# Mixture-of-experts results returned by an indirect scatter to token rows, then read back with plain block loads

A Trainium2 kernel in raw Bass, reviewed for correctness before it was run.

## The reference

~~~python
import numpy as np
import jax
import jax.numpy as jnp
def _softmax(x, axis=-1):
    return jax.nn.softmax(x, axis=axis)
def _gelu(x):
    return jax.nn.gelu(x, approximate=True)
def _silu(x):
    return jax.nn.silu(x)
def _sigmoid(x):
    return jax.nn.sigmoid(x)
def _layernorm(x, axis=-1, eps=1e-05):
    m = jnp.mean(x, axis=axis, keepdims=True)
    v = jnp.var(x, axis=axis, keepdims=True)
    return (x - m) / jnp.sqrt(v + eps)
def _scatter_add(tgt, idx, src, axis=0):
    return tgt.at[idx].add(src)
def _segment_sum(src, seg, n):
    return jax.ops.segment_sum(src, seg, n)
kernel_name = 'mk_prb_d1_jaxref_r8_70d9e1'
def setup_inputs(seed: int=0):
    np.random.seed(seed)
    _w = jnp.asarray
    def _L0_attn_setup():
        import jax, jax.numpy as jnp
        import numpy as np
        import math
        HID = 256
        HEADS = 16
        HEAD_DIM = HID // HEADS
        SEQ = 512
        BATCH = 1
        ROPE_THETA = 10000.0
        START_RATIO = 0.1
        RECENT_RATIO = 0.25
        def _rope_sin_cos(seq_len, dtype):
            theta = 1.0 / ROPE_THETA ** (jnp.arange(0, HEAD_DIM, 2, dtype=jnp.float32) / HEAD_DIM)
            sinusoid = jnp.arange(seq_len, dtype=jnp.float32)[:, None] * theta[None, :]
            return (jnp.sin(sinusoid).astype(dtype), jnp.cos(sinusoid).astype(dtype))
        def _apply_rope(x, sin, cos):
            x1, x2 = (x[..., 0::2], x[..., 1::2])
            return jnp.concatenate([x1 * cos - x2 * sin, x1 * sin + x2 * cos], axis=-1)
        key = jax.random.key(seed)
        ks = jax.random.split(key, 9)
        s = 0.02
        return {'hidden_states': jax.random.normal(ks[0], (BATCH, SEQ, HID), jnp.float32), 'Wq': jax.random.normal(ks[1], (HID, HID), jnp.float32) * s, 'bq': jnp.zeros((HID,), jnp.float32), 'Wk': jax.random.normal(ks[2], (HID, HID), jnp.float32) * s, 'bk': jnp.zeros((HID,), jnp.float32), 'Wv': jax.random.normal(ks[3], (HID, HID), jnp.float32) * s, 'bv': jnp.zeros((HID,), jnp.float32), 'Wo': jax.random.normal(ks[4], (HID, HID), jnp.float32) * s, 'bo': jnp.zeros((HID,), jnp.float32)}
    _L0_attn_in = _L0_attn_setup()
    def _L0_ffn_setup():
        import jax, jax.numpy as jnp
        import numpy as np
        B, S, H, I, E = (2, 256, 256, 176, 8)
        TOP_K = 2
        key = jax.random.key(seed)
        k0, k1, k2, k3, k4 = jax.random.split(key, 5)
        scale = float(np.sqrt(2.0 / (H + I)))
        return {'hidden_states': jax.random.normal(k0, (B, S, H), dtype=jnp.float32), 'router_w': jax.random.normal(k1, (E, H), dtype=jnp.float32) * H ** (-0.5), 'gate_w': jax.random.normal(k2, (E, I, H), dtype=jnp.float32) * scale, 'up_w': jax.random.normal(k3, (E, I, H), dtype=jnp.float32) * scale, 'down_w': jax.random.normal(k4, (E, H, I), dtype=jnp.float32) * scale}
    _L0_ffn_in = _L0_ffn_setup()
    _d = {'L0_attn_hidden_states': _L0_attn_in['hidden_states'], 'L0_attn_Wq': _L0_attn_in['Wq'], 'L0_attn_bq': _L0_attn_in['bq'], 'L0_attn_Wk': _L0_attn_in['Wk'], 'L0_attn_bk': _L0_attn_in['bk'], 'L0_attn_Wv': _L0_attn_in['Wv'], 'L0_attn_bv': _L0_attn_in['bv'], 'L0_attn_Wo': _L0_attn_in['Wo'], 'L0_attn_bo': _L0_attn_in['bo'], 'L0_ffn_router_w': _L0_ffn_in['router_w'], 'L0_ffn_gate_w': _L0_ffn_in['gate_w'], 'L0_ffn_up_w': _L0_ffn_in['up_w'], 'L0_ffn_down_w': _L0_ffn_in['down_w']}
    _x0 = _d['L0_attn_hidden_states']
    _d['L0_attn_hidden_states'] = jax.random.normal(jax.random.fold_in(jax.random.key(seed), 1), (1, 2048, 256), dtype=_x0.dtype)
    del _x0
    return _d
def reference(L0_attn_hidden_states, L0_attn_Wq, L0_attn_bq, L0_attn_Wk, L0_attn_bk, L0_attn_Wv, L0_attn_bv, L0_attn_Wo, L0_attn_bo, L0_ffn_router_w, L0_ffn_gate_w, L0_ffn_up_w, L0_ffn_down_w):
    def _L0_attn_ref(hidden_states, Wq, bq, Wk, bk, Wv, bv, Wo, bo):
        import jax, jax.numpy as jnp
        import numpy as np
        import math
        HID = 256
        HEADS = 16
        HEAD_DIM = HID // HEADS
        SEQ = 512
        BATCH = 1
        ROPE_THETA = 10000.0
        START_RATIO = 0.1
        RECENT_RATIO = 0.25
        def _rope_sin_cos(seq_len, dtype):
            theta = 1.0 / ROPE_THETA ** (jnp.arange(0, HEAD_DIM, 2, dtype=jnp.float32) / HEAD_DIM)
            sinusoid = jnp.arange(seq_len, dtype=jnp.float32)[:, None] * theta[None, :]
            return (jnp.sin(sinusoid).astype(dtype), jnp.cos(sinusoid).astype(dtype))
        def _apply_rope(x, sin, cos):
            x1, x2 = (x[..., 0::2], x[..., 1::2])
            return jnp.concatenate([x1 * cos - x2 * sin, x1 * sin + x2 * cos], axis=-1)
        b, s, _ = hidden_states.shape
        def proj(W, bias):
            y = jnp.einsum('bsd,ed->bse', hidden_states, W) + bias
            return y.reshape(b, s, HEADS, HEAD_DIM).transpose(0, 2, 1, 3)
        q = proj(Wq, bq)
        k = proj(Wk, bk)
        v = proj(Wv, bv)
        sin, cos = _rope_sin_cos(s, hidden_states.dtype)
        q = _apply_rope(q, sin, cos)
        k = _apply_rope(k, sin, cos)
        scale = 1.0 / math.sqrt(HEAD_DIM)
        scores = jnp.einsum('bhqd,bhkd->bhqk', q, k) * scale
        start_budget = math.ceil(START_RATIO * s)
        recent_budget = math.ceil(RECENT_RATIO * s)
        pos = np.arange(s)
        cam = jnp.asarray((pos < start_budget) | (pos >= s - recent_budget))
        neg = jnp.finfo(scores.dtype).min
        scores = jnp.where(cam[None, None, None, :], scores, neg)
        attn = jax.nn.softmax(scores, axis=-1)
        out = jnp.einsum('bhqk,bhkd->bhqd', attn, v)
        out = out.transpose(0, 2, 1, 3).reshape(b, s, HID)
        return jnp.einsum('bsd,ed->bse', out, Wo) + bo
    def _L0_ffn_ref(hidden_states, router_w, gate_w, up_w, down_w):
        import jax, jax.numpy as jnp
        import numpy as np
        B, S, H, I, E = (2, 256, 256, 176, 8)
        TOP_K = 2
        b, s, h = hidden_states.shape
        e = router_w.shape[0]
        x = hidden_states.reshape(-1, h)
        logits = jnp.einsum('th,eh->te', x, router_w)
        top_vals, top_idx = jax.lax.top_k(logits, TOP_K)
        top_w = jax.nn.softmax(top_vals, axis=-1)
        expert = top_idx[:, 0]
        weight = top_w[:, 0]
        gate = jnp.einsum('th,eih->eti', x, gate_w)
        up = jnp.einsum('th,eih->eti', x, up_w)
        act = jax.nn.silu(gate) * up
        out_e = jnp.einsum('eti,ehi->eth', act, down_w)
        combine = jax.nn.one_hot(expert, e, dtype=x.dtype) * weight[:, None]
        out = jnp.einsum('eth,te->th', out_e, combine)
        return out.reshape(b, s, h)
    x = L0_attn_hidden_states
    xn = _layernorm(x, axis=-1)
    x = x + _L0_attn_ref(xn, L0_attn_Wq, L0_attn_bq, L0_attn_Wk, L0_attn_bk, L0_attn_Wv, L0_attn_bv, L0_attn_Wo, L0_attn_bo) + _L0_ffn_ref(xn, L0_ffn_router_w, L0_ffn_gate_w, L0_ffn_up_w, L0_ffn_down_w)
    return x
_drawn_inputs = setup_inputs
def setup_inputs(seed=0):
    import zlib
    import numpy as np
    out = dict(_drawn_inputs(seed))
    spreads = {'L0_attn_bq': (0.0, 0.8),
     'L0_attn_bk': (0.0, 0.8),
     'L0_attn_bv': (0.0, 0.28),
     'L0_attn_bo': (0.0, 0.1)}
    factors = {'L0_attn_Wq': 8.0, 'L0_attn_Wk': 8.0, 'L0_attn_Wv': 8.0}
    for name, (base, spread) in spreads.items():
        noise = np.random.default_rng([zlib.crc32(name.encode()), seed]).standard_normal(out[name].shape)
        drawn = base * np.exp(spread * noise) if base else spread * noise
        out[name] = jnp.asarray(drawn.astype(out[name].dtype))
    for name, factor in factors.items():
        out[name] = (out[name] * factor).astype(out[name].dtype)
    return out
~~~

## The kernel before

This version passed the check below.

Parts that the change does not touch are left out, as marked.

~~~python
from contextlib import ExitStack
import concourse.bass as bass
from concourse import mybir
ALU = mybir.AluOpType
ACT = mybir.ActivationFunctionType
AX = mybir.AxisListType
F32 = mybir.dt.float32
BF16 = mybir.dt.bfloat16
F16 = mybir.dt.float16
I32 = mybir.dt.int32
U32 = mybir.dt.uint32
P = 128
S, HID, HEADS = 2048, 256, 16
DH = HID // HEADS
NT = S // P
HC = HID // P
START = -(-S // 10)
RECENT = S // 4
NK = START + RECENT
E, I = 8, 176
IH = I // 2
EPS = 1e-5
SCALE = DH ** -0.5
NSLOT = NT + E - 1
QB = 512
NQB = S // QB
CHUNKS = [(0, P, 0), (P, START - P, 1)] + [
    (START + P * j, P, (S - RECENT) // P + j) for j in range(RECENT // P)]
NCH = len(CHUNKS)
KR = 6 * DH
KM = KR + 2
UNITS = NCH * NQB
RING = 3
VW = 32
CW = 32
LOADS = 6 * 16
NWIDE = 512
NTAIL = NK - NWIDE
ORDER = ("SMSMSNSMP" + "MNSSMSMP" + "NSSMSMNSP" + "SMMSSNSP" + "TMSSMNSSMSMP" + "SNSMSMSNP")
ORDER_14 = ("SMSMSNSMP" + "MNSSMSMP" + "NSSMSMNSP" + "SSTSSP" + "SSSSP" + "SSSSSP")
assert (ORDER.count("S"), ORDER.count("M"), ORDER.count("N"), ORDER.count("P")) == (UNITS, NT, NT // 2, NCH)
assert [ORDER_14.count(c) for c in "SMNTP"] == [UNITS, NT // 2, NT // 4, 1, NCH]
ROUNDS = (HEADS - 4) // RING
XR = 4
EARLY_MAX = 6 * 512
EARLY_TILES = [(0, t) for t in range(NT)] + [(1, t) for t in range(NT // 2)]
TURN_AT = 19
EARLY_AT = {7 + n: (None, n) for n in range(7)}
EARLY_AT.update({14 + n: (7 + 2 * n, 8 + 2 * n) for n in range(7)})
EARLY_AT.update({21: (None, 21), NSLOT: (22, None), NSLOT + 1: (23, None)})
assert sorted(n for pair in EARLY_AT.values() for n in pair if n is not None) == list(range(len(EARLY_TILES)))
C_ID, C_TRI, C_ONE, C_CNT = 0, P, 2 * P, 3 * P
C_REV = C_CNT + NT
C_SLOT = C_REV + E
C_END = C_SLOT + NSLOT
def layer(nc, x_d, wqk_d, wv_d, wo_d, bqk_d, bvo_d, rt_d, gu_d, dn_d, tab_d, const_d,
          q_dram, k_dram, o_dram, sum_dram, recip_dram, sorted_dram, y_dram, out_d):
    with ExitStack() as ctx:
        def sb(name, shape, dt=F32):
            return ctx.enter_context(nc.sbuf_tensor(name, shape, dt))
        def sem(name):
            return ctx.enter_context(nc.semaphore(name))
        x_sb = sb("x_sb", [P, NT, HID])
        xn = sb("xn", [P, NT, HID])
        y_tok = xn
        xnT = sb("xnT", [P, HC, S])
        attnT = xnT
# ... lines 68 to 104 left out
        hot, upto, later, row_e, mine = (sb(n, [P, E * NT]) for n in ("hot", "upto", "later", "row_e", "mine"))
        by_expert = [ap[:].rearrange("p (e t) -> p e t", e=E) for ap in (hot, row_e, mine)]
        by_token = [ap[:].rearrange("p (e t) -> p t e", e=E) for ap in (hot, row_e, mine)]
        tk = {n: sb("tk_" + n, [P, NT]) for n in
              ("top", "second", "gap", "ratio", "denom", "weight", "row")}
        before_me = o_st[2][:, 0:P]
        filled, tiles = (sb(n, [P, E], U32) for n in ("filled", "tiles"))
        tiles_upto = sb("tiles_upto", [P, 1 + E])
        first_row = sb("first_row", [P, E])
        past = sb("past", [P, NSLOT, E - 1])
        expert_f = sb("expert_f", [P, NSLOT])
        expert = sb("expert", [P, NSLOT], I32)
        row_of = sb("row_of", [P, NT], U32)
        row_lane, row_slot = (sb(n, [P, NT], U32) for n in ("row_lane", "row_slot"))
        row_lane_f = sb("row_lane_f", [P, NT])
        token_id = sb("token_id", [P, NT], I32)
        token_of = sb("token_of", [P, NSLOT], U32)
        ys = [sb(f"ys{n}", [P, HID]) for n in range(XR)]
        temps = probs[:, :, :].rearrange("p r n -> p (r n)")
        xsT, th, ga, hid, hidT = [], [], [], [], []
        at = 0
        for n in range(2):
            for group, rows, size in ((xsT, P, HC * P), (th, P, I), (ga, P, I), (hid, P, I)):
                group.append(temps[0:rows, at:at + size])
                at += size
            hidT.append(temps[0:IH, at:at + 2 * P] if n == 0 else hidT_1[:])
            at += 2 * P if n == 0 else 0
        logits_T = o_st[0]
        xs = [o_st[n // 2][:, HID * (n % 2):HID * (n % 2) + HID] for n in range(XR)]
        last_recip = o_st[1]
        xn_dram = sorted_dram[0:S, :]
# ... lines 136 to 142 left out
        ps = ctx.enter_context(nc.psum_tensor("ps", [P, 8 * 512], F32))
        def bank(n):
            return ps[:, 512 * n:512 * n + 512]
        def wide_count(h, t):
            return h * NT + (t - len(EARLY_TILES))
        def tail_count(h, pair):
            return h * (NT // 2) + (pair - len(EARLY_TILES) // 2)
        turned_neg = ps[0:2 * NT, 2048 - P // 2:2048].bitcast(BF16)
        turn_bank = 4 + (TURN_AT + 1) % 2
        early_turned_neg = ps[0:2 * NT, 512 * turn_bank + 512 - P // 2:512 * turn_bank + 512].bitcast(BF16)
        slot_sums = bank(1)[:, 2 * NT * E:2 * NT * E + NSLOT]
        ident, tri, ones = (const[:, c:c + P] for c in (C_ID, C_TRI, C_ONE))
        x_in = [sem(f"x_in{g}") for g in range(4)]
# ... lines 156 to 164 left out
        logits_ready, logits_read = sem("logits_ready"), sem("logits_read")
        logits_T_ready, logits_T_copied = sem("logits_T_ready"), sem("logits_T_copied")
        hot_ready, rank_ready = sem("hot_ready"), sem("rank_ready")
        upto_ready, rank_read = sem("upto_ready"), sem("rank_read")
        gap_ready, ratio_ready, route_ready = sem("gap_ready"), sem("ratio_ready"), sem("route_ready")
        proj_ready, proj_read, cos_ready, sin_ready = (
            sem(n) for n in ("proj_ready", "proj_read", "cos_ready", "sin_ready"))
        turned_ready, hi_ready, rest_ready, mid_ready, lo_ready = (
            sem(n) for n in ("turned_ready", "hi_ready", "rest_ready", "mid_ready", "lo_ready"))
        parts_stored = [sem(f"parts_stored{n}") for n in range(2)]
        v_in_psum, v_read = sem("v_in_psum"), sem("v_read")
        ones_ready, id16_ready, iota_ready = sem("ones_ready"), sem("id16_ready"), sem("iota_ready")
        lane_ready, slot_ready, slots_summed, token_ready = (
            sem(n) for n in ("lane_ready", "slot_ready", "slots_summed", "token_ready"))
        xn_stored, residual_ready, expert_ready = sem("xn_stored"), sem("residual_ready"), sem("expert_ready")
        xs_in = [sem(f"xs_in{n}") for n in range(XR)]
        ys_stored = [sem(f"ys_stored{n}") for n in range(XR)]
        xs_turned, xsT_ready, gu_done, tanh_done, half_done, hid_done = (
            sem(n) for n in ("xs_turned", "xsT_ready", "gu_done", "tanh_done", "half_done", "hid_done"))
        hid_turned, hidT_ready, down_done, ys_ready = (
            sem(n) for n in ("hid_turned", "hidT_ready", "down_done", "ys_ready"))
        gathered = sem("gathered")
        qk_loaded, v_loaded = sem("qk_loaded"), sem("v_loaded")
        q_late = [sem(f"q_late{b}") for b in range(1, NQB)]
        max_scored, max_reduced = sem("max_scored"), sem("max_reduced")
        wide_scored, wide_reduced, tail_scored, tail_reduced, max_joined = (
            sem(n) for n in ("wide_scored", "wide_reduced", "tail_scored", "tail_reduced", "max_joined"))
        neg_hi, neg_ready, neg_turned, neg_copied, neg_loaded = (
            sem(n) for n in ("neg_hi", "neg_ready", "neg_turned", "neg_copied", "neg_loaded"))
        scored, exp_done, pv_done, o_copied, o_stored = (
            sem(n) for n in ("scored", "exp_done", "pv_done", "o_copied", "o_stored"))
        attn_in = [sem(f"attn_in{n}") for n in range(3)]
        last_in = [sem(f"last_in{b}") for b in range(NQB)]
        last_inverted = sem("last_inverted")
# ... lines 199 to 202 left out
        PROJ = [(0, 0, START, 0), (0, S - RECENT, RECENT, START)] + [
            (1, QB * b, QB, QB * b) for b in range(NQB)]
        NPROJ = len(PROJ)
        LAST = NPROJ - 1
# ... lines 207 to 209 left out
        V_ORDER = (0, 1, 4, 5, 2, 3)
# ... lines 211 to 217 left out
        def _(sp):
# ... lines 219 to 231 left out
            def store_part(u, part):
                is_q, t0, n, c0 = PROJ[u]
                sp.wait_ge((hi_ready, mid_ready, lo_ready)[part], u + 1)
                dst = (q_dram if is_q else k_dram)[part, :, c0:c0 + n].rearrange("(p two) n -> p two n", two=2)
                sp.dma_start(dst, parts[:, u % 2, part, :, 0:n]).then_inc(parts_stored[u % 2], 16)
# ... lines 237 to 248 left out
            def load_q(h, slot, part, c0=0, c1=S, done=qk_loaded):
                row, times = ((0, 3), (3, 2), (5, 1))[part]
                sp.dma_start(q_op[slot][DH * row:DH * (row + times), c0:c1],
                             q_dram[part:part + 1, bass.ds(h * DH, DH), c0:c1].rearrange("a d n -> d a n"
                                                                                     ).broadcast_to([DH, times, c1 - c0])
                             ).then_inc(done, 16)
            def load_k(h, slot, part):
                row, parts_of = ((0, 3), (3, 2), (5, 1))[part]
                sp.dma_start(k_op[slot][DH * row:DH * (row + parts_of), :],
                             k_dram[0:parts_of, bass.ds(h * DH, DH), :].rearrange("c d n -> d c n")
                             ).then_inc(qk_loaded, 16)
            def load_head(h, slot):
                for part in range(3):
                    load_q(h, slot, part)
                    load_k(h, slot, part)
            def store_ys(t):
                sp.wait_ge(ys_ready, t + 1)
                sp.dma_start(y_dram[t * P:t * P + P, :], ys[t % XR][:]).then_inc(ys_stored[t % XR], 16)
            def load_q_block(b, done):
                for part in range(3):
                    load_q(0, 0, part, QB * b, QB * b + QB, done)
            for u, part in ((0, 1), (0, 2), (1, 0), (1, 1), (1, 2)):
                store_part(u, part)
            STORE_AT = {2: ((2, 0),), 3: ((2, 1), (2, 2)), 5: ((3, 0),), 6: ((3, 1), (3, 2)), 7: ((4, 0),),
                        8: ((4, 1),), 9: ((4, 2),), 12: ((LAST, 0),), 13: ((LAST, 1), (LAST, 2))}
            for s in range(2, NSLOT):
                store_ys(s - 2)
                for u, part in STORE_AT.get(s, ()):
                    store_part(u, part)
                if s == 2:
                    for n in range(2):
                        sp.wait_ge(parts_stored[n], 48)
                    for part in range(3):
                        load_k(0, 0, part)
                if s == 4:
                    sp.wait_ge(parts_stored[0], 2 * 48)
                    load_q_block(0, qk_loaded)
                if s == 7:
                    sp.wait_ge(parts_stored[1], 2 * 48)
# ... lines 288 to 301 left out
            def store_o(h, slot):
                sp.wait_ge(o_copied, h + 1)
                sp.dma_start(sum_dram[bass.ds(h, 1), :].rearrange("a (b n) -> (a b) n", b=NQB),
                             o_st[slot][DH:P:VW, :]).then_inc(sum_stored, 16)
                for b in range(NQB):
                    sp.dma_start(o_dram[bass.ds(h * DH, DH), QB * b:QB * b + QB],
                                 o_st[slot][VW * b:VW * b + DH, :]).then_inc(o_stored, 16)
                sp.wait_ge(sum_stored, (h + 1) * 16)
                sp.dma_start(sum_c[:, slot, :], sum_dram[bass.ds(h, 1), :].rearrange("a (p f) -> (a p) f", p=P)
                             ).then_inc(sum_in, 16)
            def store_recip(h, slot):
                sp.wait_ge(recip_done, h + 1)
                sp.dma_start(recip_dram[bass.ds(h, 1), :].rearrange("a (p f) -> (a p) f", p=P),
                             recip_c[:, slot, :]).then_inc(recip_stored, 16)
            def head_step(h, k, first=False, load=True, turn=True):
# ... lines 317 to 323 left out
                    load_neg(h + 1, (k + 1) % RING)
                if not first:
                    store_recip(h - 1, (k - 1) % RING)
            def load_attn(h0, h1, done):
                m, p0, p1 = h0 * DH // P, h0 * DH % P, (h1 - 1) * DH % P + DH
                sp.wait_ge(o_stored, 16 * NQB * h1)
                sp.dma_start(attnT[p0:p1, m, :], o_dram[h0 * DH:h1 * DH, :]).then_inc(done, 16)
                sp.wait_ge(recip_stored, 16 * h1)
                for h in range(h0, h1):
                    sp.dma_start(recips[h * DH % P:h * DH % P + DH, m, :],
                                 recip_dram[h:h + 1, :].broadcast_to([DH, S])).then_inc(done, 16)
            load_neg(0, 0)
            for t in range(NSLOT - 2, NSLOT):
                store_ys(t)
            head_step(0, 0, first=True)
            head_step(1, 1)
            with sp.Fori(0, ROUNDS) as i:
                for j in range(RING):
                    head_step(i * RING + 2 + j, (2 + j) % RING)
            head_step(14, 2, load=False)
            load_attn(0, HEADS // 2, attn_in[0])
            load_attn(HEADS // 2, HEADS - 2, attn_in[1])
            head_step(15, 0, load=False, turn=False)
            load_attn(HEADS - 2, HEADS - 1, attn_in[2])
            sp.wait_ge(o_copied, HEADS)
            for b in range(NQB):
                sp.dma_start(attnT[P - DH:P, HC - 1, QB * b:QB * b + QB],
                             o_st[0][VW * b:VW * b + DH, :]).then_inc(last_in[b], 16)
            sp.wait_ge(last_inverted, 1)
# ... lines 353 to 356 left out
            for pair in range(NT // 2):
                sp.wait_ge(out_ready, pair + 1)
                sp.dma_start(ov[:, 2 * pair:2 * pair + 2, :], x_sb[:, 2 * pair:2 * pair + 2, :]
                             ).then_inc(out_stored, 16)
            sp.wait_ge(out_stored, 16 * (NT // 2))
        @block.gpsimd
        def _(pool):
            for n in range(RING):
                pool.memset(k_op[n][KR:KM, :], 1.0).then_inc(ones_ready, 1)
                pool.wait_ge(ones_ready, n + 1)
            pool.iota(lane, [[1, P]], base=0, channel_multiplier=0).then_inc(iota_ready, 1)
            pool.wait_ge(iota_ready, 1)
            pool.iota(token_id[:], [[P, NT]], base=0, channel_multiplier=1).then_inc(iota_ready, 1)
            pool.wait_ge(iota_ready, 2)
            pool.tensor_copy(lane16, lane).then_inc(iota_ready, 1)
            pool.wait_ge(iota_ready, 3)
            pool.memset(v_all[:], 1.0).then_inc(ones_ready, 1)
            pool.wait_ge(ones_ready, RING + 1)
            def gather(t):
                if t >= XR:
                    pool.wait_ge(xs_turned, t - XR + 1)
                pool.indirect_dma_start(
                    out=xs[t % XR], out_offset=None, in_=xn_dram,
                    in_offset=bass.IndirectOffsetOnAxis(ap=token_of[:, t:t + 1], axis=0)
                ).then_inc(xs_in[t % XR], 16)
            def copy_v(h, slot):
                pool.tensor_copy(v_op[slot][:], v_all[:, bass.ds(h * (NCH * VW), NCH * VW)]
                                 ).then_inc(v_loaded, 1)
            pool.wait_ge(xn_stored, 16 * 4)
            pool.wait_ge(token_ready, 1)
            for t in range(NSLOT):
                gather(t)
                if t == 6:
                    pool.wait_ge(v_read, NCH)
                    for h in range(RING):
                        copy_v(h, h)
            pool.wait_ge(route_ready, 1)
            pool.wait_ge(lo_ready, NPROJ)
            for n in range(XR):
                pool.wait_ge(ys_stored[n], 16 * len(range(n, NSLOT, XR)))
            pool.wait_ge(wv_in, 32)
            def gather_result(t):
                pool.indirect_dma_start(
                    out=y_tok[:, t, :], out_offset=None, in_=y_dram,
                    in_offset=bass.IndirectOffsetOnAxis(ap=row_of[:, t:t + 1], axis=0)
                ).then_inc(gathered, 16)
                pool.tensor_tensor(x_sb[:, t, :], x_sb[:, t, :], bvo[:, HID:2 * HID], ALU.add
                                   ).then_inc(residual_ready, 1)
            for h in range(RING, HEADS):
                pool.wait_ge(pv_done, (h - 2) * NCH)
                copy_v(h, h % RING)
                for t in range(2 * (h - RING), min(2 * (h - RING) + 2, NT)):
                    gather_result(t)
        @block.tensor
        def _(pe):
            def turn_pair(pair):
                b = pair % 4
                if pair >= 4:
                    pe.wait_ge(xnT_ready, pair - 3)
                if pair % 2 == 0 or pair == NT // 2 - 1:
                    pe.wait_ge(xn_ready, pair // 2 + 1)
                else:
                    pe.wait_ge(xn_on_act, pair // 2 + 1)
                for m in range(HC):
                    for j in range(2):
# ... lines 422 to 427 left out
            def project_v(c):
                rows, tile = CHUNKS[c][1:]
                for m in range(HC):
                    ins = pe.matmul(v_bank(c), xnT[:, m, P * tile:P * tile + rows],
                                    wv[:, HID * m:HID * m + HID], start=m == 0, stop=m == HC - 1)
                ins.then_inc(v_in_psum, 1)
# ... lines 434 to 480 left out
            for c in V_ORDER[4:]:
                project_v(c)
            pe.wait_ge(slot_ready, 1)
            for t in range(NT):
                pe.wait_ge(lane_ready, t + 1)
                ins = pe.matmul(slot_sums, at_lane[:, t, :], token_in_slot[:, t, :],
                                start=t == 0, stop=t == NT - 1)
            ins.then_inc(slots_summed, 1)
            for u in (2, 3):
                project(u)
            def turn_rows(t):
                slot = t % XR
                pe.wait_ge(xs_in[slot], (t // XR + 1) * 16)
                if t > 0:
                    pe.wait_ge(xsT_ready, t)
# ... lines 496 to 511 left out
            def down(t, b, free=True):
                e = expert_of.pop(t)
                pe.wait_ge(hidT_ready, t + 1)
                if free:
                    pe.wait_ge(ys_ready, t - 1)
                else:
                    pe.wait_ge(v_read, (2, 6)[t])
# ... lines 519 to 564 left out
            def expert_step(s):
# ... lines 566 to 574 left out
                if s == TURN_AT:
                    pe.wait_ge(ys_ready, s - 2)
                    turn_neg(0, 0, early_turned_neg)
                if s in PROJECT_IN:
# ... lines 579 to 586 left out
                if s == min(EARLY_AT):
                    pe.wait_ge(qk_loaded, LOADS)
                    pe.wait_ge(proj_read, 2 * NPROJ)
                if after is not None:
                    early_max_tile(after)
                if 1 <= s <= NSLOT:
                    turn_hidden(s - 1, (s + 1) % 2)
            PROJECT_IN = {0: (4, 1), 1: (LAST, 0), 2: (LAST, 1)}
# ... lines 595 to 615 left out
            def head_step(h, k, first=False, rest_of_next=True, start_after=True):
                u = j = pair = p = 0
                for what in ORDER if start_after or not rest_of_next else ORDER_14:
                    if what == "S":
                        c, b = divmod(u, NQB)
                        c0, rows, _ = CHUNKS[c]
                        if first and u == 0:
                            pe.wait_ge(ys_ready, NSLOT)
                        if first and u == RING - 1:
                            pe.wait_ge(max_reduced, len(EARLY_TILES))
                        if not (first and u < RING):
                            pe.wait_ge(exp_done, h * UNITS + u - (RING - 1))
# ... lines 628 to 683 left out
        def _(dve):
# ... lines 685 to 690 left out
            def moments(g):
# ... lines 692 to 701 left out
                dve.tensor_scalar(var[:, 4 * g:4 * g + 4], mv[:, 4 * g:4 * g + 4, 1], EPS, None,
                                  ALU.add).then_inc(var_ready, 1)
            def normalize(g):
                dve.wait_ge(std_ready, g + 1)
# ... lines 706 to 764 left out
            step(dve.tensor_tensor_scan(te["count"][:].rearrange("p t e -> p (t e)"), same_token[:],
                                        te["best"][:].rearrange("p t e -> p (t e)"), 0.0, ALU.mult, ALU.add))
            settle()
            dve.scalar_tensor_tensor(by_token[0], te["count"][:], 1.0, te["best"][:], ALU.is_equal, ALU.mult
                                     ).then_inc(hot_ready, 1)
            dve.wait_ge(hot_ready, 1)
            dve.tensor_tensor_scan(upto[:], later[:], hot[:], 0.0, ALU.mult, ALU.add).then_inc(upto_ready, 1)
            dve.tensor_copy(by_block("logit"), logits).then_inc(logits_read, 1)
            step(dve.tensor_scalar(te["gone"][:], by_token[0], -3.0e38, None, ALU.mult))
            settle()
            dve.wait_ge(logits_read, 1)
            step(dve.tensor_tensor(te["rest"][:], te["logit"][:], te["gone"][:], ALU.add))
            def route():
                dve.wait_ge(rank_ready, 1)
                total = bank(1)[:, NT * E:2 * NT * E].rearrange("p (e t) -> p e t", e=E)[:, :, NT - 1:NT]
                step(dve.tensor_scalar(filled[:].rearrange("p (e a) -> p e a", a=1), total, float(P - 1), None,
                                       ALU.add))
                settle()
                step(dve.tensor_scalar(tiles[:], filled[:], P.bit_length() - 1, None, ALU.logical_shift_right))
                settle()
                step(dve.tensor_tensor_scan(tiles_upto[:, 1:1 + E], ones[:, 0:E], tiles[:], 0.0,
                                            ALU.mult, ALU.add))
                settle()
                step(dve.tensor_scalar(first_row[:], tiles_upto[:, 0:E], float(P), None, ALU.mult))
                settle()
                dve.tensor_tensor(by_expert[1], bank(1)[:, 0:NT * E].rearrange("p (e t) -> p e t", e=E),
                                  first_row[:].rearrange("p (e a) -> p e a", a=1).broadcast_to([P, E, NT]),
                                  ALU.add).then_inc(rank_read, 1)
                dve.wait_ge(rank_read, 1)
                step(dve.tensor_tensor(mine[:], row_e[:], hot[:], ALU.mult))
                settle()
                step(dve.tensor_reduce(tk["row"][:], by_token[2], AX.X, ALU.add))
                settle()
                dve.tensor_copy(row_of[:], tk["row"][:]).then_inc(route_ready, 1)
            def slot_of_tokens():
                dve.wait_ge(route_ready, 1)
                step(dve.tensor_scalar(row_slot[:], row_of[:], 7, None, ALU.logical_shift_right))
                step(dve.tensor_scalar(row_lane[:], row_of[:], P - 1, None, ALU.bitwise_and))
                settle()
                def over_slots(ap):
                    return ap.rearrange("p (t a) -> p t a", a=1).broadcast_to([P, NT, NSLOT])
                step(dve.tensor_copy(row_lane_f[:], row_lane[:]))
                step(dve.tensor_tensor(
                    in_slot, const[:, C_SLOT:C_SLOT + NSLOT].rearrange("p (a s) -> p a s", a=1
                                                                       ).broadcast_to([P, NT, NSLOT]),
                    over_slots(row_slot[:]), ALU.is_equal))
                dve.wait_ge(iota_ready, 3)
                settle()
                dve.tensor_tensor(token_in_slot, in_slot, over_slots(token_id[:]), ALU.mult
                                  ).then_inc(slot_ready, 1)
                for t in range(NT):
                    dve.tensor_scalar(at_lane[:, t, :], lane16, row_lane_f[:, t:t + 1], None, ALU.is_equal
                                      ).then_inc(lane_ready, 1)
            def second_best():
                step(dve.tensor_reduce(tk["second"][:], te["rest"][:], AX.X, ALU.max))
                settle()
                dve.tensor_tensor(tk["gap"][:], tk["second"][:], tk["top"][:], ALU.subtract
                                  ).then_inc(gap_ready, 1)
            def copy_token_of():
                dve.wait_ge(slots_summed, 1)
                dve.tensor_copy(token_of[:], slot_sums).then_inc(token_ready, 1)
            def experts():
                ends = tiles_upto[:, 1:E].rearrange("p (a e) -> p a e", a=1)
                step(dve.tensor_tensor(
                    past[:], ends.broadcast_to([P, NSLOT, E - 1]),
                    const[:, C_SLOT:C_SLOT + NSLOT].rearrange("p (s a) -> p s a", a=1
                                                              ).broadcast_to([P, NSLOT, E - 1]), ALU.is_le))
                settle()
                step(dve.tensor_reduce(expert_f[:], past[:], AX.X, ALU.add))
                settle()
                dve.tensor_copy(expert[:], expert_f[:]).then_inc(expert_ready, 1)
            def weights():
                dve.wait_ge(ratio_ready, 1)
                step(dve.tensor_scalar(tk["denom"][:], tk["ratio"][:], 1.0, None, ALU.add))
                settle()
                step(dve.reciprocal(tk["weight"][:], tk["denom"][:]))
# ... lines 841 to 846 left out
            def lowest(u):
                n = PROJ[u][2]
                dve.wait_ge(mid_ready, u + 1)
                dve.tensor_tensor(parts[:, u % 2, 2, :, 0:n], rot_of(u, 1), parts[:, u % 2, 1, :, 0:n],
                                  ALU.subtract).then_inc(lo_ready, 1)
            v_view = v_all[:].rearrange("p (h c w) -> p h c w", h=HEADS, c=NCH)
            def add_bv(n):
                c = V_ORDER[n]
                rows = CHUNKS[c][1]
                dve.wait_ge(v_in_psum, n // 2 * 2 + 2)
                dve.tensor_tensor(v_view[0:rows, :, c, 0:DH], v_bank(c).rearrange("p (h d) -> p h d", h=HEADS),
                                  bvo[0:rows, 0:HID].rearrange("p (h d) -> p h d", h=HEADS),
                                  ALU.add).then_inc(v_read, 1)
            route()
            slot_of_tokens()
# ... lines 862 to 874 left out
            def early_reduce_tile(n):
                h, t = EARLY_TILES[n]
                dve.wait_ge(max_scored, n + 1)
                dve.tensor_reduce(mx[:, h, t:t + 1], ps[:, EARLY_MAX:EARLY_MAX + NK], AX.X, ALU.max
                                  ).then_inc(max_reduced, 1)
            def reduce_pair(h, pair, slot):
                for t in (2 * pair, 2 * pair + 1):
                    dve.wait_ge(wide_scored, wide_count(h, t) + 1)
                    dve.tensor_reduce(mx[:, slot, t:t + 1], bank(t % 2)[:, 0:NWIDE], AX.X, ALU.max
                                      ).then_inc(wide_reduced, 1)
                dve.wait_ge(tail_scored, tail_count(h, pair) + 1)
                dve.tensor_reduce(mx_tail[:, slot, 2 * pair:2 * pair + 2],
                                  bank(2)[:, 0:2 * NTAIL].rearrange("p (t n) -> p t n", t=2), AX.X, ALU.max
                                  ).then_inc(tail_reduced, 1)
            def join(h, slot):
# ... lines 890 to 993 left out
            head_step(14, 2, start_after=False)
            def divide(m, p0, p1, b, done=None):
                rows = slice(p0, p1)
                cols = slice(QB * b, QB * b + QB)
                ins = dve.tensor_tensor(attnT[rows, m, cols], attnT[rows, m, cols], recips[rows, m, cols],
                                        ALU.mult)
                if done is not None:
                    ins.then_inc(done, 1)
            dve.wait_ge(attn_in[0], 16 * (1 + HEADS // 2))
            for b in range(NQB):
                divide(0, 0, P, b, attn_ready)
            dve.wait_ge(residual_ready, NT)
            dve.wait_ge(gathered, 16 * NT)
            for t in range(NT):
                dve.scalar_tensor_tensor(x_sb[:, t, :], y_tok[:, t, :], tk["weight"][:, t:t + 1],
                                         x_sb[:, t, :], ALU.mult, ALU.add).then_inc(y_added, 1)
            invert(14, 2)
            dve.wait_ge(attn_in[1], 16 * (1 + HEADS // 2 - 2))
            for b in range(NQB):
                divide(1, 0, P - 2 * DH, b)
            dve.wait_ge(o_copied, HEADS)
            dve.wait_ge(o_stored, 16 * NQB * (HEADS - 2))
            dve.reciprocal(last_recip[:], o_st[0][:]).then_inc(last_inverted, 1)
            dve.wait_ge(attn_in[2], 32)
            for b in range(NQB):
# ... lines 1019 to 1021 left out
            for pair in range(NT // 2):
                dve.wait_ge(out_proj, pair + 1)
                both = x_sb[:, 2 * pair:2 * pair + 2, :].rearrange("p t d -> p (t d)")
                dve.tensor_tensor(both, bank(pair), both, ALU.add).then_inc(out_ready, 1)
        @block.scalar
        def _(act):
# ... lines 1028 to 1041 left out
            def biased(u, odd):
# ... lines 1043 to 1047 left out
                if u >= 4:
                    act.wait_ge(lo_ready, u - 3)
                act.activation(rot[u % 4][:, 1 + 2 * odd, 0:n], proj_bank(u, odd), ACT.Identity,
                               bias=bqk[:, col:col + 1], scale=1.0).then_inc(proj_read, 1)
# ... lines 1052 to 1084 left out
            BIASED_IN = {0: (4, 1), 2: (LAST, 0), 3: (LAST, 1)}
            HIGH_IN = {2: 2, 5: 3, 7: 4, 12: LAST}
            MID_IN = {1: 1, 3: 2, 6: 3, 8: 4, 13: LAST}
            def expert_step(s):
# ... lines 1089 to 1100 left out
                if s >= 2:
                    slot = (s - 2) % XR
                    act.wait_ge(down_done, s - 1)
                    if s - 2 >= XR:
                        act.wait_ge(ys_stored[slot], (s - 2) // XR * 16)
                    act.copy(ys[slot][:], bank(4 + b)[:, 0:HID]).then_inc(ys_ready, 1)
                if 1 <= s <= NSLOT:
                    copy_hidden(s - 1)
# ... lines 1109 to 1131 left out
            def head_step(h, k, first=False):
                for u in range(UNITS):
# ... lines 1134 to 1137 left out
                    act.wait_ge(scored, h * UNITS + u + 1)
                    act.activation(prob[c][0:rows, QB * b:QB * b + QB], bank(4 + u % RING)[0:rows, :],
                                   ACT.Exp, scale=SCALE).then_inc(exp_done, 1)
                    if u == NQB - 1 and not first:
# ... lines 1142 to 1150 left out
def _tables():
    import numpy as np
    f = np.float32
    theta = f(1.0) / np.power(f(10000.0), np.arange(0, DH, 2, dtype=f) / f(DH))
    angle = np.arange(S, dtype=f)[:, None] * theta[None, :]
    sin, cos = np.sin(angle).T, np.cos(angle).T
    tab = np.stack([np.tile(cos, (P // (DH // 2), 1)), np.tile(sin, (P // (DH // 2), 1))], axis=1)
# ... lines 1158 to 1165 left out
def kernel(L0_attn_hidden_states, L0_attn_Wq, L0_attn_bq, L0_attn_Wk, L0_attn_bk, L0_attn_Wv, L0_attn_bv,
# ... lines 1167 to 1176 left out
    wk, wq, bk, bq = (np.asarray(a) for a in (L0_attn_Wk, L0_attn_Wq, L0_attn_bk, L0_attn_bq))
    gate_up = np.concatenate([np.asarray(L0_ffn_gate_w), np.asarray(L0_ffn_up_w)], axis=1)
    gate_up = gate_up.transpose(0, 2, 1).reshape(E, HC, P, 2 * I).transpose(2, 0, 1, 3).reshape(P, -1)
    down = np.asarray(L0_ffn_down_w).transpose(0, 2, 1).reshape(E, 2, IH, HID).transpose(2, 0, 1, 3)
    tab, const = _tables()
    arrays = {
        "x": np.asarray(L0_attn_hidden_states).reshape(S, HID),
        "wqk": np.concatenate([turned(wk[split]), turned(wq[split])], axis=1),
        "wv": turned(L0_attn_Wv),
        "wo": turned(L0_attn_Wo),
        "bqk": np.concatenate([column(bk[split]), column(bq[split])], axis=1),
        "bvo": np.concatenate([np.asarray(L0_attn_bv), np.asarray(L0_attn_bo)]).reshape(1, 2 * HID),
        "rt": np.pad(turned(L0_ffn_router_w).reshape(P, HC, E), ((0, 0), (0, 0), (0, VW - E))).reshape(P, -1),
        "gu": gate_up,
        "dn": down.reshape(IH, -1),
        "tab": tab,
        "const": const,
    }
    arrays = {n + "_in": np.ascontiguousarray(a) for n, a in arrays.items()}
    nc = bacc.Bacc("TRN2", target_bir_lowering=False, num_devices=1)
    ins = [nc.dram_tensor(n, a.shape, F32, kind="ExternalInput").ap() for n, a in arrays.items()]
    scratch = [nc.dram_tensor(n, shape, dt, kind="Internal").ap() for n, shape, dt in (
        ("q_parts", (3, HID, S), BF16), ("k_parts", (3, HID, NK), BF16),
        ("attn_out", (HID, S), F32), ("softmax_sums", (HEADS, S), F32),
        ("softmax_recips", (HEADS, S), F32), ("sorted_rows", (NSLOT * P, HID), F32),
        ("sorted_results", (NSLOT * P, HID), F32))]
    out = nc.dram_tensor("out", (S, HID), F32, kind="ExternalOutput").ap()
    layer(nc, *ins, *scratch, out)
    res = run_bass_kernel_spmd(nc, [arrays], core_ids=[0])
    return res.results[0]["out"].reshape(1, S, HID)
~~~

## The change

The expert phase used to store each slot's result in sorted order and gather it back per token with sixteen indirect DMAs. This version has GpSimd scatter each finished slot straight to its token's row of a DRAM buffer, so that four large sequential loads on the sync queue can bring the results back. Token ids are numbered from 1, so an empty lane, which sums to 0, lands in a spare row 0 that nobody reads. Scatters follow the input gathers by `LAG = 8` slots, and the loads are placed around the first two attention heads.

~~~diff
--- before.py
+++ after.py
@@ -41,8 +41,9 @@
 assert (ORDER.count("S"), ORDER.count("M"), ORDER.count("N"), ORDER.count("P")) == (UNITS, NT, NT // 2, NCH)
 assert [ORDER_14.count(c) for c in "SMNTP"] == [UNITS, NT // 2, NT // 4, 1, NCH]
 ROUNDS = (HEADS - 4) // RING
 XR = 4
+LAG = 8
 EARLY_MAX = 6 * 512
 EARLY_TILES = [(0, t) for t in range(NT)] + [(1, t) for t in range(NT // 2)]
 TURN_AT = 19
 EARLY_AT = {7 + n: (None, n) for n in range(7)}
@@ -117,9 +118,9 @@
         row_of = sb("row_of", [P, NT], U32)
         row_lane, row_slot = (sb(n, [P, NT], U32) for n in ("row_lane", "row_slot"))
         row_lane_f = sb("row_lane_f", [P, NT])
         token_id = sb("token_id", [P, NT], I32)
-        token_of = sb("token_of", [P, NSLOT], U32)
+        token_of, result_row = (sb(n, [P, NSLOT], U32) for n in ("token_of", "result_row"))
         ys = [sb(f"ys{n}", [P, HID]) for n in range(XR)]
         temps = probs[:, :, :].rearrange("p r n -> p (r n)")
         xsT, th, ga, hid, hidT = [], [], [], [], []
         at = 0
@@ -173,18 +174,18 @@
             sem(n) for n in ("turned_ready", "hi_ready", "rest_ready", "mid_ready", "lo_ready"))
         parts_stored = [sem(f"parts_stored{n}") for n in range(2)]
         v_in_psum, v_read = sem("v_in_psum"), sem("v_read")
         ones_ready, id16_ready, iota_ready = sem("ones_ready"), sem("id16_ready"), sem("iota_ready")
-        lane_ready, slot_ready, slots_summed, token_ready = (
-            sem(n) for n in ("lane_ready", "slot_ready", "slots_summed", "token_ready"))
+        lane_ready, slot_ready, slots_summed, token_ready, result_row_ready = (
+            sem(n) for n in ("lane_ready", "slot_ready", "slots_summed", "token_ready", "result_row_ready"))
         xn_stored, residual_ready, expert_ready = sem("xn_stored"), sem("residual_ready"), sem("expert_ready")
         xs_in = [sem(f"xs_in{n}") for n in range(XR)]
         ys_stored = [sem(f"ys_stored{n}") for n in range(XR)]
         xs_turned, xsT_ready, gu_done, tanh_done, half_done, hid_done = (
             sem(n) for n in ("xs_turned", "xsT_ready", "gu_done", "tanh_done", "half_done", "hid_done"))
         hid_turned, hidT_ready, down_done, ys_ready = (
             sem(n) for n in ("hid_turned", "hidT_ready", "down_done", "ys_ready"))
-        gathered = sem("gathered")
+        results_in = sem("results_in")
         qk_loaded, v_loaded = sem("qk_loaded"), sem("v_loaded")
         q_late = [sem(f"q_late{b}") for b in range(1, NQB)]
         max_scored, max_reduced = sem("max_scored"), sem("max_reduced")
         wide_scored, wide_reduced, tail_scored, tail_reduced, max_joined = (
@@ -260,20 +261,19 @@
             def load_head(h, slot):
                 for part in range(3):
                     load_q(h, slot, part)
                     load_k(h, slot, part)
-            def store_ys(t):
-                sp.wait_ge(ys_ready, t + 1)
-                sp.dma_start(y_dram[t * P:t * P + P, :], ys[t % XR][:]).then_inc(ys_stored[t % XR], 16)
+            def load_results(g):
+                rows = y_dram[1 + 4 * P * g:1 + 4 * P * (g + 1), :].rearrange("(t p) d -> p t d", p=P)
+                sp.dma_start(y_tok[:, 4 * g:4 * g + 4, :], rows).then_inc(results_in, 16)
             def load_q_block(b, done):
                 for part in range(3):
                     load_q(0, 0, part, QB * b, QB * b + QB, done)
             for u, part in ((0, 1), (0, 2), (1, 0), (1, 1), (1, 2)):
                 store_part(u, part)
             STORE_AT = {2: ((2, 0),), 3: ((2, 1), (2, 2)), 5: ((3, 0),), 6: ((3, 1), (3, 2)), 7: ((4, 0),),
                         8: ((4, 1),), 9: ((4, 2),), 12: ((LAST, 0),), 13: ((LAST, 1), (LAST, 2))}
             for s in range(2, NSLOT):
-                store_ys(s - 2)
                 for u, part in STORE_AT.get(s, ()):
                     store_part(u, part)
                 if s == 2:
                     for n in range(2):
@@ -332,12 +332,16 @@
                 for h in range(h0, h1):
                     sp.dma_start(recips[h * DH % P:h * DH % P + DH, m, :],
                                  recip_dram[h:h + 1, :].broadcast_to([DH, S])).then_inc(done, 16)
             load_neg(0, 0)
-            for t in range(NSLOT - 2, NSLOT):
-                store_ys(t)
             head_step(0, 0, first=True)
+            for n in range(XR):
+                sp.wait_ge(ys_stored[n], 16 * len(range(n, NSLOT, XR)))
+            for g in range(2):
+                load_results(g)
             head_step(1, 1)
+            for g in range(2, 4):
+                load_results(g)
             with sp.Fori(0, ROUNDS) as i:
                 for j in range(RING):
                     head_step(i * RING + 2 + j, (2 + j) % RING)
             head_step(14, 2, load=False)
@@ -365,9 +369,9 @@
                 pool.memset(k_op[n][KR:KM, :], 1.0).then_inc(ones_ready, 1)
                 pool.wait_ge(ones_ready, n + 1)
             pool.iota(lane, [[1, P]], base=0, channel_multiplier=0).then_inc(iota_ready, 1)
             pool.wait_ge(iota_ready, 1)
-            pool.iota(token_id[:], [[P, NT]], base=0, channel_multiplier=1).then_inc(iota_ready, 1)
+            pool.iota(token_id[:], [[P, NT]], base=1, channel_multiplier=1).then_inc(iota_ready, 1)
             pool.wait_ge(iota_ready, 2)
             pool.tensor_copy(lane16, lane).then_inc(iota_ready, 1)
             pool.wait_ge(iota_ready, 3)
             pool.memset(v_all[:], 1.0).then_inc(ones_ready, 1)
@@ -383,31 +387,34 @@
                 pool.tensor_copy(v_op[slot][:], v_all[:, bass.ds(h * (NCH * VW), NCH * VW)]
                                  ).then_inc(v_loaded, 1)
             pool.wait_ge(xn_stored, 16 * 4)
             pool.wait_ge(token_ready, 1)
-            for t in range(NSLOT):
+            def scatter(t):
+                pool.wait_ge(ys_ready, t + 1)
+                pool.indirect_dma_start(
+                    out=y_dram, out_offset=bass.IndirectOffsetOnAxis(ap=result_row[:, t:t + 1], axis=0),
+                    in_=ys[t % XR][:], in_offset=None
+                ).then_inc(ys_stored[t % XR], 16)
+            for t in range(LAG):
                 gather(t)
-                if t == 6:
+                if t == LAG - 2:
                     pool.wait_ge(v_read, NCH)
                     for h in range(RING):
                         copy_v(h, h)
-            pool.wait_ge(route_ready, 1)
-            pool.wait_ge(lo_ready, NPROJ)
-            for n in range(XR):
-                pool.wait_ge(ys_stored[n], 16 * len(range(n, NSLOT, XR)))
+            pool.wait_ge(result_row_ready, 1)
+            for t in range(LAG, NSLOT + LAG):
+                if t < NSLOT:
+                    gather(t)
+                scatter(t - LAG)
             pool.wait_ge(wv_in, 32)
-            def gather_result(t):
-                pool.indirect_dma_start(
-                    out=y_tok[:, t, :], out_offset=None, in_=y_dram,
-                    in_offset=bass.IndirectOffsetOnAxis(ap=row_of[:, t:t + 1], axis=0)
-                ).then_inc(gathered, 16)
+            def add_bias(t):
                 pool.tensor_tensor(x_sb[:, t, :], x_sb[:, t, :], bvo[:, HID:2 * HID], ALU.add
                                    ).then_inc(residual_ready, 1)
             for h in range(RING, HEADS):
                 pool.wait_ge(pv_done, (h - 2) * NCH)
                 copy_v(h, h % RING)
                 for t in range(2 * (h - RING), min(2 * (h - RING) + 2, NT)):
-                    gather_result(t)
+                    add_bias(t)
         @block.tensor
         def _(pe):
             def turn_pair(pair):
                 b = pair % 4
@@ -821,9 +828,10 @@
                 dve.tensor_tensor(tk["gap"][:], tk["second"][:], tk["top"][:], ALU.subtract
                                   ).then_inc(gap_ready, 1)
             def copy_token_of():
                 dve.wait_ge(slots_summed, 1)
-                dve.tensor_copy(token_of[:], slot_sums).then_inc(token_ready, 1)
+                dve.tensor_scalar(token_of[:], slot_sums, -1.0, 0.0, ALU.add, ALU.max).then_inc(token_ready, 1)
+                dve.tensor_copy(result_row[:], slot_sums).then_inc(result_row_ready, 1)
             def experts():
                 ends = tiles_upto[:, 1:E].rearrange("p (a e) -> p a e", a=1)
                 step(dve.tensor_tensor(
                     past[:], ends.broadcast_to([P, NSLOT, E - 1]),
@@ -1002,9 +1010,9 @@
             dve.wait_ge(attn_in[0], 16 * (1 + HEADS // 2))
             for b in range(NQB):
                 divide(0, 0, P, b, attn_ready)
             dve.wait_ge(residual_ready, NT)
-            dve.wait_ge(gathered, 16 * NT)
+            dve.wait_ge(results_in, 16 * 4)
             for t in range(NT):
                 dve.scalar_tensor_tensor(x_sb[:, t, :], y_tok[:, t, :], tk["weight"][:, t:t + 1],
                                          x_sb[:, t, :], ALU.mult, ALU.add).then_inc(y_added, 1)
             invert(14, 2)
@@ -1198,9 +1206,9 @@
     scratch = [nc.dram_tensor(n, shape, dt, kind="Internal").ap() for n, shape, dt in (
         ("q_parts", (3, HID, S), BF16), ("k_parts", (3, HID, NK), BF16),
         ("attn_out", (HID, S), F32), ("softmax_sums", (HEADS, S), F32),
         ("softmax_recips", (HEADS, S), F32), ("sorted_rows", (NSLOT * P, HID), F32),
-        ("sorted_results", (NSLOT * P, HID), F32))]
+        ("token_results", (1 + S, HID), F32))]
     out = nc.dram_tensor("out", (S, HID), F32, kind="ExternalOutput").ap()
     layer(nc, *ins, *scratch, out)
     res = run_bass_kernel_spmd(nc, [arrays], core_ids=[0])
     return res.results[0]["out"].reshape(1, S, HID)
~~~

## The check

The check is the build for the chip, then a run in the instruction-level simulator with its race detector on. The run must end, and the outputs must be finite and agree with the reference within bounds. The ways it can end:

A. it passes
B. a data race: two accesses to the same memory (SBUF, PSUM or DRAM) that nothing orders, a PSUM bank conflict among them
C. a semaphore race: a wait that different increments can meet, or an increment or clear that is not ordered with a wait and can change what the wait sees
D. deadlock or hang: instructions wait on each other for ever, whether the build finds the cycle, the simulator stops, or the run times out
E. NaN or inf turns up in an output or on the way
F. wrong values: finite, but they differ from the reference by more than the check allows
G. a read of memory that was never written or still holds another tile's data, or an access out of bounds
H. the build refuses the kernel: no space, an operand or instruction that the hardware rules do not allow, or a check of the builder such as low-precision accumulation
I. the chip stops the program with an error

## The review, before the run

**Indices and values.** `token_id` now runs from 1 to 2048. If the one-hot operands are fp16, as `lane16` suggests, 2048 is still exact. `slot_sums` is 0 for an empty lane. `token_of` is max(sum − 1, 0), so padding gathers token 0, which is finite. `result_row` is at most 2048 and `token_results` has 2049 rows, so nothing is out of bounds. Each token is in one slot, so rows 1..2048 are all written and the load meets no NaN. The view `"(t p) d -> p t d"` from row 1 + 512g matches token 128t + p. Safe.

**Counts.** `ys_stored[n]` ends at 6, 6, 6 and 5 times 16, and SP waits for exactly `16 * len(range(n, NSLOT, XR))`. Four loads give `results_in` 64, which DVE awaits. Scatter t+4 follows scatter t through ACT's `ys_stored` wait before it rewrites `ys[slot]`. The `ys` buffers and each `ys_stored` counter are therefore ordered.

**Deadlock.** ACT step s needs scatter s−6. Pool issues that after gather s+2, which needs `xs_turned` ≥ s−1. Row s−2 is turned before `down(s-2)`, which ACT already awaits. The `v_read` wait stays at t = 6, and PE needs `v_read` 6 by `down(1)` anyway. No cycle.

**Reuse of `xn` as `y_tok`.** Pool lost its `lo_ready` wait, but SP already waits for `lo_ready` NPROJ in `store_part(LAST, 2)`. It waits for all scatters before `load_results`. Safe.

**SP without the `store_ys` pacing.** Part stores and the `load_neg(0, 0)` at PE step 19 still pace it. Head 1's load needs the last q part, long after PE's step 7 wait on `qk_loaded`. Head 2's load follows the turn at step 19, after head 1's early tiles begin at 18. This looks safe unless a head slot shares memory with expert data in the omitted lines.

**PSUM bank 1.** `copy_token_of` now reads `slot_sums` twice, and `token_ready` rides on the first read. The path `token_ready` → gather → `xs_in` → `turn_rows` does not cover the second read into `result_row`. If the first expert write to bank 1 is in `turn_rows`, that is a write after an unordered read. If it comes after a later DVE signal such as `expert_ready`, it is covered. The omitted lines decide.

**DRAM writes of the scatter: least trust.** The old stores went to disjoint row blocks. Now every slot's padded lanes name row 0. With 2048 tokens, 8 experts and 23 slots, most experts end in a partly filled slot, about every two or three slots. Wholly empty slots at the end send all 128 lanes to row 0.

Scatter t waits only for `ys_ready` t+1. Through the four-deep ring this proves scatter t−4 complete, and says nothing of t−1, t−2 or t−3. Suppose slots 2 and 4 are both padded. Scatter 4 is issued after `ys_ready` 5, which implies `ys_stored[0]` ≥ 16, that is scatter 0. Scatter 2 signals `ys_stored[2]`, which nothing awaits before scatter 4.

Two in-flight DMAs therefore write the same bytes of row 0 with different values. The Trainium skill's page on DMA says that sharing a queue or engine does not order two DMAs; only the completion semaphore does. It also asks for unique destination indices within one scatter.

Row 0 is never read, so the numbers survive. A race detector looks for unordered writes, not for harm. If it books an indirect write as the whole `y_dram` tensor, every neighbouring pair of scatters conflicts. The change passes only if the detector orders one queue's DMAs or ignores indirect DRAM writes.

Chances: A 36%, B 51%, C 3%, D 3%, E 1%, F 2%, G 2%, H 2%, I 0%.

Forecast: B

## The result

The version failed with a data race.

~~~text
RaceCondition: Single-core race (core 0)
WRITE(token_results) without proper synchronization with prior op WRITE(token_results) that updates ys_stored1 to 16, but this WRITE only waited on ys_stored1 >= 0. Both are SDMA packets (numbered per (queue, engine) ring, over the whole run, in the order their producers registered them): prior is packets on SWDGE queue 0 (qPoolDynamic) engines 14,15 (#11 on engine 0); current is packets on SWDGE queue 0 (qPoolDynamic) engines 0,1,2,3,4,5,6,7,8,9,10,11,12,13,14,15 (#17 on engine 0): the two DMAs spray these bytes over their engines differently (or the simulator does not know which engine moves [cut]
Prior Instruction I-523 :  PL DMACopy out=[dt.float32@token_results_set:[[256, 2049], [1, 256]]] in=[dt.float32@ys1_set:[[256, 128], [1, 256]], dt.uint32@result_row_set+1:[[23, 128], [1, 1]], R[Pool_last_index_521]] queue=qPoolDynamic mode=Copy oob_is_err=True cce_op=AluOpType.bypass single_packet=False ant_dge_precooked=False  update:S[ys_stored1]+=16
Current Instruction I-547 :  PL DMACopy out=[dt.float32@token_results_set:[[256, 2049], [1, 256]]] in=[dt.float32@ys0_set:[[256, 128], [1, 256]], dt.uint32@result_row_set+4:[[23, 128], [1, 1]], R[Pool_last_index_545]] queue=qPoolDynamic mode=Copy oob_is_err=True cce_op=AluOpType.bypass single_packet=False ant_dge_precooked=False  update:S[ys_stored0]+=16
~~~

## The repair

A later version passed the same check. Against the failing version:

~~~diff
--- before.py
+++ after.py
@@ -384,18 +384,20 @@
                     in_offset=bass.IndirectOffsetOnAxis(ap=token_of[:, t:t + 1], axis=0)
                 ).then_inc(xs_in[t % XR], 16)
             def copy_v(h, slot):
                 pool.tensor_copy(v_op[slot][:], v_all[:, bass.ds(h * (NCH * VW), NCH * VW)]
                                  ).then_inc(v_loaded, 1)
             pool.wait_ge(xn_stored, 16 * 4)
             pool.wait_ge(token_ready, 1)
             def scatter(t):
                 pool.wait_ge(ys_ready, t + 1)
+                if t > 0:
+                    pool.wait_ge(ys_stored[(t - 1) % XR], ((t - 1) // XR + 1) * 16)
                 pool.indirect_dma_start(
                     out=y_dram, out_offset=bass.IndirectOffsetOnAxis(ap=result_row[:, t:t + 1], axis=0),
                     in_=ys[t % XR][:], in_offset=None
                 ).then_inc(ys_stored[t % XR], 16)
             for t in range(LAG):
                 gather(t)
                 if t == LAG - 2:
                     pool.wait_ge(v_read, NCH)
                     for h in range(RING):
~~~

## Why

**The fault.** `token_id` is now numbered from `base=1`, and an empty lane of a slot sums to 0 in `slot_sums`. `dve.tensor_copy(result_row[:], slot_sums)` turns that into row 0 of `token_results`. Every padded lane of every slot therefore writes row 0, while rows 1 to 2048 have one writer each. The earlier `store_ys` wrote disjoint blocks, `y_dram[t * P:t * P + P, :]`, so its stores could overlap in time freely.

The only wait in `scatter(t)` is `pool.wait_ge(ys_ready, t + 1)`. Behind it, ACT waits on `act.wait_ge(ys_stored[slot], (s - 2) // XR * 16)` before it refills `ys[slot]`. That proves scatter t−4 complete. It says nothing of the three scatters in between.

**The message.** The prior instruction reads `ys1_set` with `result_row_set+1`, so it is scatter 1. The current one reads `ys0_set` with `result_row_set+4`, so it is scatter 4. The ring numbers agree. Counting Pool's indirect DMAs from zero, eight gathers come first, then gather and scatter alternate. Scatter 1 is #11 and scatter 4 is #17.

Scatter 4 waits for `ys_ready` 5, which carries `ys_stored[0]` ≥ 16, that is scatter 0. Nothing carries `ys_stored[1]` ≥ 16. The tool says so: "this WRITE only waited on ys_stored1 >= 0".

**Which bytes.** The code allows only row 0 to be shared, and the engine lists fit that. The prior's packets are on engines 14 and 15 only. By the DMA page's 128-partition swizzle, partitions 120 to 127 lie on those two engines, which would suit a short padded tail in slot 1. The current one uses all sixteen.

If the detector booked each scatter as the whole tensor, the prior's list should not be so narrow. The message is cut, the routing counts are not printed, and it allows that the simulator may not know the engine. Row 0 is therefore a strong inference rather than a printed fact.

**The repair.** For t > 0 Pool now also waits for `ys_stored[(t - 1) % XR]` to reach `((t - 1) // XR + 1) * 16`, which is the full completion of scatter t−1. For scatter 4 that is `ys_stored[3]` ≥ 16. Scatter 3 was itself issued only after scatter 2 had landed, and scatter 2 after scatter 1. The chain puts all 23 scatters in order.

This is a real order, held by completion semaphores, so it removes the race and does not merely hide it. The two added lines are the whole repair.

The repair leaves several lanes of one scatter naming row 0 inside a single DMA, and the version passed, so that is not what the check refused. The same pass leaves `copy_token_of`, the reuse of `xn` as `y_tok` and the `load_results` waits unchanged.

**Not settled.** The time that the serialised scatters cost is not shown. Sending padded lanes to separate spare rows would also remove the overlap; not run.

## On a chip

By the code the outputs should not change on a chip: the only shared row is row 0, `load_results` starts at row 1, and SP waits for every `ys_stored` count first. The Trainium skill's page on DMA says the same queue or engine does not order two DMAs' writes, so the order is truly open there and row 0's contents would be arbitrary. No chip run is shown.

## The review in hindsight

The review forecast B and named the cause. The step that decided it was "Through the four-deep ring this proves scatter t−4 complete, and says nothing of t−1, t−2 or t−3", joined to the remark that padded lanes of every slot name row 0. It also saw that the numbers survive because row 0 is never read, and still expected an objection to the unordered writes.

Its worked pair was slots 2 and 4, and the tool reported scatters 1 and 4. The reasoning is the same, since the pair depends on which slots are padded.

Its side case, "If it books an indirect write as the whole `y_dram` tensor", is not what the message suggests: the prior's engine list is narrow.

The doubt over the second read of `slot_sums` in bank 1 was rightly left to omitted lines. The repaired version keeps that read and passed.

## What to carry to other kernels

When block stores become an indirect scatter, list the destinations that several DMAs can share, and above all the dump row that padding goes to. For each pair of scatters that share one, find the completion wait between them: a ring of N source buffers proves only the scatters N or more trips back, and the issuing queue alone does not order their writes. A row that nobody reads can still count as an unordered write in the race detector. Chain each scatter on the one before it, with the exact count for that slot's semaphore.
